# A change to a kernel

A Trainium2 kernel in Tile. Each change is traced through the code before it is run; then its result is given, and at the end why.

## The inputs

The reference program's inputs, by name, type and shape:

~~~text
x: float32 [4, 256, 56, 56]
L0_conv_w1: float32 [32, 256]
L0_conv_b1: float32 [32]
L0_conv_w2: float32 [32, 256]
L0_conv_b2: float32 [32]
L0_conv_w3: float32 [256, 256]
L0_conv_b3: float32 [256]
L0_conv_wp: float32 [2, 2]
L0_conv_bp: float32 [2]
L0_conv_bn1_g: float32 [34]
L0_conv_bn1_b: float32 [34]
L0_conv_bn1_m: float32 [34]
L0_conv_bn1_v: float32 [34]
L0_conv_cw1: float32 [32, 34]
L0_conv_bn2_g: float32 [32]
L0_conv_bn2_b: float32 [32]
L0_conv_bn2_m: float32 [32]
L0_conv_bn2_v: float32 [32]
L0_conv_cw2: float32 [32, 32]
L0_conv_cb2: float32 [32]
L1_attn_qkv_w: float32 [768, 256]
L1_attn_qkv_b: float32 [768]
L1_attn_proj_w: float32 [256, 256]
L1_attn_proj_b: float32 [256]
L1_ffn_attention_mask: float32 [8, 1, 1, 4096]
L1_ffn_wr: float32 [256, 1]
L1_ffn_br: float32 [1]
L1_ffn_w1: float32 [256, 1024]
L1_ffn_b1: float32 [1024]
L1_ffn_w2: float32 [1024, 256]
L1_ffn_b2: float32 [256]
~~~

## The kernel

This version passes the check below. Parts that the changes do not touch are left out, as marked.

~~~python
from contextlib import ExitStack
import concourse.bass as bass
import concourse.tile as tile
from concourse import mybir
from concourse._compat import with_exitstack
F32 = mybir.dt.float32
I32 = mybir.dt.int32
AF = mybir.ActivationFunctionType
ALU = mybir.AluOpType
AX = mybir.AxisListType
PSUM = bass.MemoryType.PSUM
DRAM = bass.MemoryType.DRAM
P = 128
NB = 4
C = 256
H = W = 56
HW = H * W
KS = 7
PAD = 3
KK = KS * KS
WP = W + 2 * PAD
REL = 32
SH = 8
BN_EPS = GN_EPS = 1e-5
LN_EPS = 1e-5
NH = 8
DH = 32
# ... lines 28 to 30 left out
TOPK = int(0.5 * HW) - 1
CH = 8 * W
NCH = HW // CH
NT = (HW + P - 1) // P
TB = 112
NTB = HW // TB
ROW_N = C + 4
SHIFTS = (28, 24, 20, 16, 12, 8, 4, 0)
COLS = (
# ... lines 40 to 46 left out
def view(t, offset, dims):
    return bass.AP(t.tensor, t.offset + offset, [list(t.ap[0])] + [list(d) for d in dims])
def bn_affine(nc, pool, par, n, eps, tag):
    s = pool.tile([n, 1], F32, tag=f"{tag}s", name=f"{tag}s")
    nc.scalar.activation(s, par[:, 3:4], AF.Sqrt, bias=eps)
    nc.vector.reciprocal(s, s)
    nc.vector.tensor_tensor(s, s, par[:, 0:1], ALU.mult)
    t = pool.tile([n, 1], F32, tag=f"{tag}t", name=f"{tag}t")
    nc.vector.tensor_tensor(t, s, par[:, 2:3], ALU.mult)
    nc.vector.tensor_tensor(t, par[:, 1:2], t, ALU.subtract)
    return s, t
ROW, COLUMN = 0, 1
SLOTS = (
    [(ki, 0, COLUMN, 4) for ki in range(KS)]
    + [(0, kj, ROW, 4) for kj in range(4, KS)]
# ... lines 62 to 93 stand in the diff
    dram = ctx.enter_context(tc.tile_pool(name="conv_dram", bufs=1, space=DRAM))
    x3d = dram.tile([NB, REL, NPL, PLANE], F32, name="x3d")
    a1d = dram.tile([NB, REL, HW], F32, name="a1d")
# ... lines 97 to 104 stand in the diff
    nc.scalar.dma_start(gavg, d["gavg"])
    w12 = const.tile([P, 2, 2 * REL], F32, name="w12")
    nc.scalar.dma_start(w12, d["w12T"].rearrange("(c p) o -> p c o", p=P))
    w3 = const.tile([P, 2, C], F32, name="w3")
    nc.scalar.dma_start(w3, d["w3T"].rearrange("(c p) o -> p c o", p=P))
    cw1 = const.tile([P, P], F32, name="cw1")
    nc.scalar.dma_start(cw1, d["cw1_diag"])
    cw1p = const.tile([8, P], F32, name="cw1p")
    nc.scalar.dma_start(cw1p, d["cw1_pos"])
    cw2 = const.tile([P, P], F32, name="cw2")
    nc.scalar.dma_start(cw2, d["cw2_diag"])
    turn = const.tile([P, 2, P], F32, name="turn")
    nc.scalar.dma_start(turn, d["turn"])
    same = const.tile([P, P], F32, name="same")
    nc.scalar.dma_start(same, d["same"])
    eps = const.tile([P, 1], F32, name="eps")
    nc.vector.memset(eps, GN_EPS)
# ... lines 122 to 145 stand in the diff
        mv = sp.tile([P, 2, 2], F32, tag="mv", name=f"mv{n}")
        ts = held.pop(("xa", n))
        for q in range(NCH):
            for c in range(2):
                ve.bn_stats(st[:, c, q], ts[q][:, c])
# ... lines 151 to 156 stand in the diff
        te.matmul(pm[:, 0:2], gavg, mv[:, :, 0], start=True, stop=True)
        yield
        gm = sp.tile([P, 2], F32, tag="gm", name=f"gm{n}")
        ve.tensor_copy(gm, pm[:, 0:2])
        dv = sp.tile([P, 2], F32, tag="dv", name=f"dv{n}")
        ve.tensor_tensor(dv, mv[:, :, 0], gm, ALU.subtract)
        ve.tensor_tensor(dv, dv, dv, ALU.mult)
        ve.tensor_tensor(dv, dv, mv[:, :, 1], ALU.add)
        pv = mm.tile([P, 512], F32, tag="mm", name=f"pv{n}")
        te.matmul(pv[:, 0:2], gavg, dv, start=True, stop=True)
        rs = sp.tile([P, 2], F32, tag="rs", name=f"rs{n}")
        se.activation(rs, pv[:, 0:2], AF.Sqrt, bias=eps)
        yield
        ve.reciprocal(rs, rs)
        sh = sp.tile([P, 2], F32, tag="sh", name=f"sh{n}")
        ve.scalar_tensor_tensor(sh, gm, -1.0, rs, ALU.mult, ALU.mult)
        held["norm", n] = sh, rs
# ... lines 174 to 196 stand in the diff
        less = pp.tile([8 * NS, 3 * FB4], F32, name="less")
# ... lines 198 to 206 stand in the diff
                at = b * FB4 + i * (W - PAD)
                src = bordersd[:, :, at : at + 1]
                nc.scalar.dma_start(
                    edge[:, b, :, :, i],
                    bass.AP(
                        src.tensor, src.offset,
# ... lines 213 to 245 stand in the diff
        f = slice(q * CH, (q + 1) * CH)
        at = f"{n}_{q}"
        t = held.pop(("xb", n, q))
        for c in range(2):
# ... lines 250 to 265 stand in the diff
        yield
        for g in range(2):
            pt = mm.tile([P, 512], F32, tag="mm", name=f"p3_{at}_{g}")
            for c in range(2):
                te.matmul(
                    pt[:, :CH], w3[:, c, g * P : (g + 1) * P], t[:, c],
                    start=c == 0, stop=c == 1,
# ... lines 273 to 343 stand in the diff
        return view(y[:pn], t * FB4 + PAD, [[W, (e - t) * RB], [1, INNER]])
# ... lines 345 to 357 stand in the diff
                a1[:pn].unsqueeze(1).to_broadcast([pn, m, RB, W]),
                bass.AP(
                    first.tensor, first.offset,
                    [list(first.ap[0]), [step, m], [WP, RB], [1, W]],
                ),
                ALU.subtract,
            )
        def bend(i):
            a, z = GROUPS[i]
            se.activation(y1[: size(a), a:z], y1[: size(a), a:z], AF.Relu)
        def hidden(t, e):
            p1 = p1s[t] = mm.tile([P, 512], F32, tag="mm", name=f"p1_{k}_{t}")
            n = (e - t) * RB * INNER
            te.matmul(
                p1[:, :n], cw1[: size(t)], inner(y1, t, e, size(t)),
                start=True, stop=border is None, skip_group_check=True,
            )
            if border is not None:
                te.matmul(
                    p1[:, :n], cw1p, inner(held.pop(("pos", k, t)), 0, e - t, 8),
                    start=False, stop=True, skip_group_check=True,
                )
# ... lines 380 to 388 stand in the diff
            t, e = HALVES[i]
            n = RB * 2 * PAD
            pn = size(t)
            be = p1s["placed", i] = yp.tile(
                [P, HALVES[0][1] * n], F32, tag="be", name=f"be_{k}_{i}", bufs=2
            )
            ve.scalar_tensor_tensor(
                be[:pn, : (e - t) * n], p1s.pop(("borders", i))[:pn, : (e - t) * n], s2[:pn],
                near[:pn, 1 if border is None else border, t * n : e * n],
                ALU.mult, ALU.add,
            )
        def bend_borders(i):
            t, e = HALVES[i]
            pn = size(t)
            n = RB * 2 * PAD
            se.activation(
                outer(y2, t, e, pn),
                p1s.pop(("placed", i))[:pn, : (e - t) * n].rearrange(
                    "p (r i w) -> p r i w", i=2, w=PAD
                ),
                AF.Relu,
# ... lines 410 to 417 stand in the diff
        def bend_more(t, e):
            p1 = p1s.pop(t)
            n = RB * INNER
            for a in range(t, e):
                pn = size(a)
                se.activation(
                    inner(y2, a, a + 1, pn),
                    p1[:pn, (a - t) * n : (a - t + 1) * n].rearrange("p (h w) -> p h w", w=INNER),
                    AF.Relu, bias=tb[:pn, a : a + 1], scale=s2[:pn],
                )
        def logits(t, e):
            p2 = p2s[t] = mm.tile([P, 2, 256], F32, tag="mm", name=f"p2_{k}_{t}")
# ... lines 430 to 433 left out
        def keep(t, e):
# ... lines 435 to 440 left out
        for i in range(4):
            yield "differ", i, differ, (i,)
            yield "bend", i, bend, (i,)
# ... lines 444 to 447 left out
        for i, pair in enumerate(pairs):
            yield "load_pos", 2 * i, load_pos, pair
            yield "hidden", 2 * i, hidden, pair
            yield "bend_more", 2 * i, bend_more, pair
            yield "logits", 2 * i, logits, pair
            yield "keep", 2 * i, keep, pair
    def softmax(k):
        lg = held["lg", k]
        z = zp.tile([P, 2, 256], F32, tag="z", name=f"z_{k}")
        mx = smp.tile([P, FB4], F32, tag="mx", name=f"mx_{k}")
        other = smp.tile([P, FB4], F32, tag="other", name=f"other_{k}", bufs=1)
        def begin():
            se.activation(z[:, :, :FB4], lg[:, 0:2], AF.Identity)
        def largest(*parts):
            for t, i, n in parts:
                m = z[: size(t), i : i + n, :FB4]
                ve.tensor_tensor(m, lg[: size(t), t : t + n], m, ALU.max)
        def split():
            se.activation(other, z[:, 1, :FB4], AF.Identity)
        def join():
            ve.tensor_tensor(mx, other, z[:, 0, :FB4], ALU.max)
        def turned(i):
            te.matmul(z[:, 1, :FB4], turn[:, i], mx, start=True, stop=True)
        def over_turned(i):
            ve.tensor_tensor(z[:, 1, :FB4] if i else mx, mx, z[:, 1, :FB4], ALU.max)
        def lower(a, e):
            pn = size(a)
            ve.tensor_tensor(
                lg[:pn, a:e], lg[:pn, a:e],
                z[:pn, 1:2, :FB4].to_broadcast([pn, e - a, FB4]), ALU.subtract,
            )
# ... lines 479 to 502 stand in the diff
        yield "split", 0, split, ()
        yield "join", 0, join, ()
        for i in range(2):
            yield f"turned_{i}", 0, turned, (i,)
            yield f"over_{i}", 0, over_turned, (i,)
        for i, part in enumerate(((0, 5), (5, 10), (10, 13))):
            yield f"lower_{i}", 0, lower, part
            yield f"exp_{i}", 0, exponents, part
        yield "add_up_0", 0, add_up, (0, 4)
        yield "add_up_1", 0, add_up, (4, NS)
        yield "gather", 0, gather, ()
        yield "spread", 0, spread, ()
# ... lines 515 to 521 stand in the diff
            e = exp[t] = exps.tile([P, FB4], F32, tag="exp", name=f"exp_{k}_{t}")
# ... lines 523 to 534 stand in the diff
        def add(t):
            done.append(t)
            if len(done) == 1:
                held["acc", k] = accp.tile([P, 512], F32, tag="acc", name=f"acc_{k}")
            acc = held["acc", k]
            pr = made.pop(t)
            for j in range(4):
                te.matmul(
                    acc[j * REL : (j + 1) * REL, : 2 * FB4], same[: size(t), :REL],
                    pr[: size(t), 2 * j : 2 * j + 2], start=len(done) == 1,
                    stop=len(done) == NS, skip_group_check=True,
                )
        def divide():
            o = smp.tile([P, 2, FB4], F32, tag="o", name=f"o_{k}")
            ve.tensor_tensor(
                o, held.pop(("acc", k))[:, : 2 * FB4].rearrange("p (s f) -> p s f", s=2),
                held.pop(("rz", k)).unsqueeze(1).to_broadcast([P, 2, FB4]), ALU.mult,
            )
            held["o", k] = o
        def more():
            nc.gpsimd.tensor_tensor(xr, xr, held.pop(("o", k)), ALU.add)
        def store():
# ... lines 557 to 582 stand in the diff
            step, rank = AT[name]
            parts.setdefault(k * ROUND + step + late, []).append((rank, do, of))
# ... lines 585 to 595 stand in the diff
            if r - 1 in plan:
                n, q = plan[r - 1]
                if q < 0:
                    held["xa", n] = [load(n, q) for q in range(3)]
                else:
                    held["xb", n, q] = load(n, q)
        for make, first in ((relation, "differ"), (softmax, "begin"), (values, "weights")):
            k, off = divmod(step - AT[first][0], ROUND)
            if off == 0 and 0 <= k < nk:
                enter(k, make)
        for _, do, of in sorted(parts.pop(step, []), key=lambda p: p[0]):
            do(*of)
        side = [s for s in side if next(s, held) is not held]
    assert not parts and not side
class InOrder:
    def __init__(self, tc, engine):
        self.tc, self.engine = tc, engine
    def __getattr__(self, name):
        of = getattr(self.engine, name)
        return lambda *a, **k: self.tc.keep_in_program_order(of(*a, **k))
NP = DH * (DH - 1) // 2
NF = 512
# ... lines 618 to 624 stand in the diff
    tp = ctx.enter_context(tc.tile_pool(name="t", bufs=2))
    lnp = ctx.enter_context(tc.tile_pool(name="attn_ln", bufs=2))
    outp = ctx.enter_context(tc.tile_pool(name="attn_out", bufs=2))
    tkp = ctx.enter_context(tc.tile_pool(name="tokens", bufs=2))
    slp = ctx.enter_context(tc.tile_pool(name="select", bufs=1))
    mm = ctx.enter_context(tc.tile_pool(name="attn_mm", bufs=2, space=PSUM))
    accp = ctx.enter_context(tc.tile_pool(name="attn_acc", bufs=2, space=PSUM))
    sm = ctx.enter_context(tc.tile_pool(name="attn_sm", bufs=2, space=PSUM))
    inner = ctx.enter_context(ExitStack())
    xnp = inner.enter_context(tc.tile_pool(name="xn", bufs=2))
    kp = inner.enter_context(tc.tile_pool(name="k", bufs=3))
    php = inner.enter_context(tc.tile_pool(name="phi", bufs=2))
    cp = inner.enter_context(tc.tile_pool(name="coef", bufs=2))
    stp = inner.enter_context(tc.tile_pool(name="sums", bufs=1))
    qp = inner.enter_context(tc.tile_pool(name="q", bufs=2))
    ve, te, se, sy = (
        InOrder(tc, e) for e in (nc.vector, nc.tensor, nc.scalar, nc.sync)
    )
    par = const.tile([P, len(COLS)], F32, name="apar")
# ... lines 644 to 653 left out
    pairs = const.tile([P, NF], F32, name="pairs")
# ... lines 655 to 659 left out
    own = const.tile([P, 4, DH], F32, name="own")
# ... lines 661 to 665 left out
    mean_w = const.tile([P, P], F32, name="amean")
    nc.vector.memset(mean_w, 1.0 / C)
    eps = const.tile([P, 1], F32, name="aeps")
# ... lines 669 to 673 left out
    before = const.tile([TB, TB], F32, name="before")
# ... lines 675 to 688 left out
    xns, held, later = {}, {}, []
    def load(b, q, tag):
        t = tp.tile([P, 2, CH], F32, tag=tag, name=f"{tag}{b}_{q}")
        sy.dma_start(
            t, xs[b, :, q * CH : (q + 1) * CH].rearrange("(c p) f -> p c f", p=P)
        )
        return t
    def normalise(b, q):
        t = load(b, q, "t")
        yield
        p = sm.tile([P, 512], F32, tag="sm", name=f"mean_{b}_{q}")
        for c in range(2):
            te.matmul(p[:, :CH], mean_w, t[:, c], start=c == 0, stop=c == 1)
        xc = xns[b][:, :, q * CH : (q + 1) * CH]
        ve.tensor_tensor(xc, t, p[:, :CH].unsqueeze(1).to_broadcast([P, 2, CH]), ALU.subtract)
        sq = lnp.tile([P, 2, CH], F32, tag="sq", name=f"sq_{b}_{q}", bufs=1)
        se.activation(sq, xc, AF.Square)
        yield
        n = CH // 4
        p = sm.tile([P, 512], F32, tag="sm", name=f"var_{b}_{q}")
        for c in range(2):
            for j, r in enumerate(QUARTERS):
                te.matmul(
                    p[r, :n], mean_w[:, :DH], sq[:, c, j * n : (j + 1) * n],
                    start=c == 0, stop=c == 1, skip_group_check=True,
                )
        var = lnp.tile([P, n], F32, tag="var", name=f"var_{b}_{q}")
        ve.tensor_copy(var, p[:, :n])
        yield
        rs = lnp.tile([P, CH], F32, tag="rs", name=f"rs_{b}_{q}")
        r = lnp.tile([P, 4], F32, tag="dev", name=f"dev_{b}_{q}")
        sy.dma_start(
            r[:112],
            bass.AP(var.tensor, var.offset, [[var.ap[0][0] * DH, 4], [4, 28], [1, 4]]),
        )
        yield
        yield
        se.activation(r[:112], r[:112], AF.Sqrt, bias=eps[:112])
        yield
        ve.reciprocal(r[:112], r[:112])
        flat = dram.tile([1, CH], F32, tag="flat4", name=f"flat_{b}_{q}")
        sy.dma_start(flat.rearrange("r (a w) -> (r a) w", w=4), r[:112])
        sy.dma_start(rs, flat.to_broadcast([P, CH]))
        yield
        yield
        ve.tensor_tensor(xc, xc, rs.unsqueeze(1).to_broadcast([P, 2, CH]), ALU.mult)
    def keys(b, g):
        xn = xns[b]
        accs = accp.tile([P, 512], F32, tag="acc", name=f"accs_{b}_{g}")
        accq = accp.tile([P, 512], F32, tag="acc", name=f"accq_{b}_{g}")
        held["sums", b, g] = accs, accq
        vs, kts = {}, {}
        size = lambda m: min(P, HW - m * P)
# ... lines 742 to 763 left out
        def features(m):
            mn = size(m)
            kT = kts.pop(m)
            p = [
                mm.tile([P, 2, 512], F32, tag="mm", name=f"pf{i}_{b}_{g}_{m}") for i in range(2)
# ... lines 769 to 778 left out
        def add(m, phi):
            mn = size(m)
            v, ls = vs.pop(m), lss[m % NKV]
            first, last = m == 0, m == NT - 1
# ... lines 783 to 801 left out
        waiting = None
        for m in range(NT):
            phi = features(m)
            if waiting:
                add(*waiting)
# ... lines 807 to 812 left out
        add(*waiting)
    def coefficients(b, g):
        at = f"{b}_{g}"
# ... lines 816 to 822 left out
        line = cp.tile([P, 1], F32, tag="line", name=f"line_{at}")
# ... lines 824 to 875 left out
        gram, line = held["form", b, g]
# ... lines 877 to 895 left out
    def queries(b):
        def add(q, g, k, phi):
            cf, cd = held["coef", b, g]
            if k == 0:
                held["acc"] = accp.tile([P, 512], F32, tag="acc", name=f"acc_{b}_{q}_{g}")
            acc = held["acc"]
# ... lines 902 to 916 left out
        waiting = None
        for q in range(NCH):
            for g in range(2):
# ... lines 920 to 924 left out
                for k in range(FB):
                    qT = held["q", b, q][0]
                    p = [
                        mm.tile([P, 2, 512], F32, tag="mm", name=f"pg{k}{i}_{b}_{q}_{g}")
# ... lines 929 to 936 left out
                    for i in range(2):
                        se.activation(
                            phi[:, 2 * i : 2 * i + 2, :CH], p[i][:, :, :CH], AF.Square,
                            bias=unit[:, int(k == FB - 1) : int(k == FB - 1) + 1],
                        )
                    if waiting:
                        add(*waiting)
                    waiting = q, g, k, phi
                    yield
        add(*waiting)
    def divide(b, q, g, av):
# ... lines 948 to 968 left out
        for h, to in enumerate(QUARTERS):
# ... lines 970 to 977 left out
    def tokens_out(b, q, both):
        t = load(b, q, "tr")
        if q == 0:
            held["rows", b] = slp.tile([TB, NTB, ROW_N], F32, tag="rows", name=f"rows_{b}")
            held["w", b] = slp.tile([TB, NTB], F32, tag="w", name=f"w_{b}", bufs=2)
        rows = held["rows", b][:, q * 4 : q * 4 + 4]
# ... lines 984 to 1006 left out
        dev = tkp.tile([TB, 4], F32, tag="dev", name=f"devt_{b}_{q}")
# ... lines 1008 to 1035 left out
    def select(b):
        rows, w = held.pop(("rows", b)), held.pop(("w", b))
# ... lines 1038 to 1077 left out
            sums = slp.tile([NTB, TB], F32, tag="blocks", name=f"blocks{name}_{b}")
# ... lines 1079 to 1084 left out
        more, equal = small(NTB, "more"), small(NTB, "equal")
# ... lines 1086 to 1091 left out
        te.matmul(p, ones, per, start=True, stop=True)
# ... lines 1093 to 1108 left out
        to = small(NTB, "to", I32)
        ve.tensor_copy(to, place)
        ve.tensor_tensor(rows[:, :, C], w, more, ALU.mult)
        own_at = rows.bitcast(I32)[:, :, C + 1]
        ve.tensor_scalar(own_at, number, float(b * HW), None, ALU.add)
        yield
        for m in range(NTB):
            nc.gpsimd.indirect_dma_start(
                us[b], bass.IndirectOffsetOnAxis(ap=to[:, m : m + 1], axis=0), rows[:, m], None
            )
            if m % 2:
                yield
    def aside():
        later[:] = [s for s in later if next(s, held) is not held]
    def run(steps):
        for _ in steps:
# ... lines 1125 to 1135 stand in the diff
        for g in range(2):
            run(keys(b, g))
            later.append(coefficients(b, g))
            aside()
        later.append(project(b, 0))
        for _ in range(5):
            aside()
        run(queries(b))
    inner.close()
    fp = ctx.enter_context(tc.tile_pool(name="ffn", bufs=2))
    w1 = fp.tile([P, 2, FF], F32, name="w1", bufs=1)
    sy.dma_start(w1, d["ffn_w1"].rearrange("(c p) o -> p c o", p=P))
# ... lines 1148 to 1151 left out
    blocks = (TOPK + TB - 1) // TB
    parts = [(b, m, min(4, blocks - m)) for b in range(NB) for m in range(0, blocks, 4)]
    def fetch(i):
        b, m, k = parts[i]
        rows = fp.tile([TB, 4, ROW_N], F32, tag="rows", name=f"frows_{i}", bufs=3)
# ... lines 1157 to 1160 left out
    def turn(i):
        k = parts[i][2]
        rows = held["part", i]
        p = mm.tile([P, 2, 512], F32, tag="mm", name=f"ft_{i}")
# ... lines 1165 to 1173 left out
    def first(i):
# ... lines 1175 to 1178 left out
            p = mm.tile([P, 2, 512], F32, tag="mm", name=f"ph_{i}_{f}")
# ... lines 1180 to 1190 left out
    def second(i):
        k = parts[i][2]
        rows, h = held.pop(("part", i)), held.pop(("h", i))
# ... lines 1194 to 1200 left out
            p = accp.tile([P, 2, C], F32, tag="acc", name=f"py_{i}_{m}")
# ... lines 1202 to 1225 left out
    for i in range(len(parts) + 1):
        if i < len(parts):
            turn(i)
        if i:
            run(second(i - 1))
        if i + 2 < len(parts):
            while later and parts[i + 2][0] == NB - 1:
                aside()
            fetch(i + 2)
        if i < len(parts):
            run(first(i))
    while later:
        aside()
def tile_hybrid(tc: tile.TileContext, d, out: bass.AP):
# ... lines 1240 to 1247 stand in the diff
    n = np.arange(NP)
    eye = np.eye(DH, dtype=np.float32)
    pairs = np.zeros((DH, NF), np.float32)
    pairs[i, n] = pairs[j, n] = 1
# ... lines 1252 to 1257 left out
    rest_to[:DH, :NF] = -0.5 * pairs
# ... lines 1259 to 1263 left out
    own = np.zeros((P, 4, DH), np.float32)
    own[np.arange(P), np.arange(P) // DH] = 1
    return {
        "pairs": np.tile(pairs, (4, 1)),
# ... lines 1268 to 1273 left out
def layouts(inputs):
# ... lines 1275 to 1302 left out
        return np.pad(lin, PAD, mode="reflect")
    def places(i, j):
# ... lines 1305 to 1307 left out
    loc_from = np.zeros((NS, 4, 2, 3 * FB4), np.float32)
    for t, (ki, kj, way, taps) in enumerate(SLOTS):
# ... lines 1310 to 1312 left out
    cw1 = c("cw1")
    return {
# ... lines 1315 to 1324 left out
        "same": np.tile(np.eye(REL, dtype=np.float32), (4, 4)),
# ... lines 1326 to 1365 left out
~~~

## The check

Each version is built for the chip and then run in the instruction-level simulator with its race detector on. The run must end, and the outputs must be finite and agree with the reference within bounds. A version can fail by a data race, a semaphore race, a deadlock, NaN or inf, wrong values, a read of memory that it has not written, or a refusal by the build. The simulator fills memory that was never written with NaN and refuses most reads of bytes that still belong to an earlier tile. Tile gives a tile its slot at its first write; tiles of one tag take their slots in the order in which the code first writes them, while other ready work may be reordered; a deadlock over slots is found when the kernel is built.

## Change 1, to the kernel above

~~~diff
--- before.py
+++ after.py
@@ -62,32 +62,34 @@
     + [(ki, 4, COLUMN, 3) for ki in range(4, KS)]
 )
 NS = len(SLOTS)
+ORDER = [0, 1, 2, 3, 4, 5, 6, 10, 11, 12, 7, 8, 9]
 POOLS = [1, 3, 5, 7, 9]
-OURS = [t for t in range(NS) if t not in POOLS]
+OURS = [i for i in range(NS) if i not in POOLS]
 GROUPS = [(0, 4), (4, 7), (7, 10), (10, 13)]
 HALVES = [(0, 10), (10, 13)]
 INNER = W - 2 * PAD
 RB = 4
 ROUND = 14
+KEPT = 12
+RING = KEPT + 3
+QUADS = (H + 2 * PAD + 3) // 4
 FB4 = RB * W
 AT = {
-    "load_relation": (-14, 0), "load_values": (14, 0),
-    "differ": (-4, 9), "bend": (-2, 8), "load_pos": (-3, 0), "hidden": (0, 6),
-    "borders_0": (0, 9), "place_borders_0": (1, 5), "bend_borders_0": (2, 2),
-    "borders_1": (9, 7), "place_borders_1": (10, 5), "bend_borders_1": (11, 5),
-    "bend_more": (1, 6), "logits": (3, 5), "keep": (4, 5),
-    "begin": (16, 8), "largest_0": (17, 7), "largest_1": (19, 7), "split": (20, 7),
-    "join": (21, 7), "turned_0": (22, 1), "over_0": (22, 7), "turned_1": (23, 4),
-    "over_1": (23, 7), "lower_0": (23, 7), "exp_0": (24, 8), "lower_1": (25, 7),
-    "exp_1": (26, 8), "lower_2": (25, 7), "exp_2": (26, 8), "add_up_0": (26, 8),
-    "add_up_1": (27, 8), "gather": (28, 7), "spread": (29, 7), "invert": (29, 8),
-    "weights": (27, 2), "ours": (28, 3), "add_ours": (29, 4), "pools": (27, 3),
-    "add_pools": (30, 4), "divide": (42, 0), "more": (42, 0), "store": (46, 0),
+    "load_relation": (-13, 0), "load_first": (24, 0), "load_values": (29, 0), "differ": (-4, 7),
+    "bend": (3, 4), "load_pos": (0, 0), "hidden": (6, 5), "borders_0": (6, 4),
+    "place_borders_0": (7, 3), "bend_borders_0": (8, 3), "borders_1": (12, 4),
+    "place_borders_1": (13, 3), "bend_borders_1": (14, 3), "bend_more": (7, 5), "logits": (10, 3),
+    "keep": (10, 4), "begin": (23, 7), "largest_0": (24, 0), "largest_1": (26, 2), "split": (28, 4),
+    "join": (28, 8), "turned_0": (29, 8), "over_0": (30, 5), "turned_1": (30, 9), "over_1": (31, 3),
+    "lower_0": (31, 7), "exp_0": (32, 3), "lower_1": (33, 9), "exp_1": (34, 1), "lower_2": (33, 0),
+    "exp_2": (34, 1), "add_up_0": (34, 6), "add_up_1": (34, 7), "gather": (35, 0),
+    "spread": (35, 9), "invert": (36, 9), "weights": (32, 7), "ours": (34, 0), "add_ours": (35, 5),
+    "pools": (33, 2), "add_pools": (38, 1), "divide": (48, 9), "more": (49, 0), "store": (55, 6),
 }
 PLANE = WP * WP
 NPL = SH + 1
 @with_exitstack
-def conv_layer(ctx: ExitStack, tc: tile.TileContext, d, xs: bass.AP):
+def conv_layer(ctx: ExitStack, tc: tile.TileContext, d, xs: bass.AP, ln0: bass.AP):
     nc = tc.nc
     x = d["x"]
     const = ctx.enter_context(tc.tile_pool(name="conv_const", bufs=1))
@@ -97,8 +99,19 @@
     posd = dram.tile([8, NS, 3 * FB4], F32, name="posd")
     bordersd = dram.tile([8, NS, 3 * FB4], F32, name="bordersd")
     insided = dram.tile([8, NS], F32, name="insided")
+    ve, te, se, sy = (
+        InOrder(tc, e) for e in (nc.vector, nc.tensor, nc.scalar, nc.sync)
+    )
+    whole_image = lambda a, n: a[n].rearrange("(c p) f -> p c f", p=P)
+    chunk = lambda q: slice(q * CH, (q + 1) * CH)
+    opening = ctx.enter_context(ExitStack())
+    x0 = opening.enter_context(tc.tile_pool(name="first", bufs=1, side="right")).tile(
+        [P, 2, HW], F32, name="x0"
+    )
+    for q in range(NCH):
+        sy.dma_start(x0[:, :, chunk(q)], whole_image(x, 0)[:, :, chunk(q)])
     par = const.tile([P, len(COLS)], F32, name="par")
-    nc.sync.dma_start(par, d["par"])
+    nc.scalar.dma_start(par, d["par"])
     pposs = const.tile([8 * NS, 7], F32, name="pposs")
     nc.scalar.dma_start(pposs, d["par_pos"])
     gavg = const.tile([P, P], F32, name="gavg")
@@ -122,24 +135,20 @@
     col = lambda name: par[:, COL[name] : COL[name] + 1]
     s1, t1 = bn_affine(nc, const, par[:, 0:4], P, eps, "bn1")
     s2, t2 = bn_affine(nc, const, par[:, 4:8], P, eps, "bn2")
+    sp1, tp1 = bn_affine(nc, const, pposs, 8 * NS, eps[: 8 * NS], "bnp")
     sh12 = const.tile([P, 1], F32, name="sh12")
     nc.vector.tensor_scalar(sh12[:REL], s1[:REL], col("b1")[:REL], t1[:REL], ALU.mult, ALU.add)
     nc.vector.tensor_scalar(
         sh12[REL : 2 * REL], s1[REL : 2 * REL], col("b2")[REL : 2 * REL], None, ALU.mult
     )
-    mm = ctx.enter_context(tc.tile_pool(name="mm", bufs=3, space=PSUM))
+    mm = ctx.enter_context(tc.tile_pool(name="mm", bufs=4, space=PSUM))
     xqp = ctx.enter_context(tc.tile_pool(name="xq", bufs=3))
     sp = ctx.enter_context(tc.tile_pool(name="pre_small", bufs=2))
     stp = ctx.enter_context(tc.tile_pool(name="stag", bufs=1))
-    ve, te, se, sy = (
-        InOrder(tc, e) for e in (nc.vector, nc.tensor, nc.scalar, nc.sync)
-    )
     held = {}
     def load(n, q):
         t = xqp.tile([P, 2, CH], F32, tag="xq", name=f"xq{n}_{q}")
-        sy.dma_start(
-            t, x[n].rearrange("(c p) f -> p c f", p=P)[:, :, q * CH : (q + 1) * CH]
-        )
+        sy.dma_start(t, whole_image(x, n)[:, :, chunk(q)])
         return t
     def statistics(n):
         st = sp.tile([P, 2, NCH, 6], F32, tag="st", name=f"st{n}")
@@ -151,6 +160,7 @@
             if len(ts) < NCH:
                 ts.append(load(n, len(ts)))
             yield
+        yield
         for c in range(2):
             ve.bn_aggr(mv[:, c], st[:, c].rearrange("p q s -> p (q s)"))
         pm = mm.tile([P, 512], F32, tag="mm", name=f"pm{n}")
@@ -174,23 +184,27 @@
     def whole(steps):
         for _ in steps:
             pass
-    held["xa", 0] = [load(0, q) for q in range(3)]
+    held["xa", 0] = [x0[:, :, chunk(q)] for q in range(NCH)]
     tb = const.tile([P, NS], F32, name="tb")
     near = const.tile([P, 3, NS * RB * 2 * PAD], F32, name="near")
-    with tc.tile_pool(name="pos", bufs=1) as pp:
-        loc = pp.tile([8 * NS, 2, 2, 3 * FB4], F32, name="loc")
-        nc.scalar.dma_start(
-            loc[:, :, 0], d["loc_at"].unsqueeze(0).to_broadcast([8 * NS, 2, 3 * FB4])
-        )
-        for j in range(2):
-            nc.scalar.dma_start(loc[j * 4 * NS : (j + 1) * 4 * NS, :, 1], d["loc_from"])
+    pp = opening.enter_context(tc.tile_pool(name="pos", bufs=1))
+    loc = pp.tile([8 * NS, 2, 2, 3 * FB4], F32, name="loc")
+    nc.scalar.dma_start(
+        loc[:, :, 0], d["loc_at"].unsqueeze(0).to_broadcast([8 * NS, 2, 3 * FB4])
+    )
+    for j in range(2):
+        nc.scalar.dma_start(loc[j * 4 * NS : (j + 1) * 4 * NS, :, 1], d["loc_from"])
+    whole(statistics(0))
+    def positions():
         pl = pp.tile([8 * NS, 2, 3 * FB4], F32, name="pl")
         ve.tensor_scalar(pl, loc[:, 0], pposs[:, 4:5], None, ALU.mult)
+        yield
         ve.scalar_tensor_tensor(pl, loc[:, 1], pposs[:, 5:6], pl, ALU.mult, ALU.add)
+        yield
         ve.tensor_scalar(pl, pl, pposs[:, 6:7], None, ALU.add)
-        sp1, tp1 = bn_affine(nc, const, pposs, 8 * NS, eps[: 8 * NS], "bnp")
         cen = pp.tile([8 * NS, 3 * FB4], F32, name="cen")
         ve.tensor_tensor(cen, pl[:, 0], pl[:, 1], ALU.subtract)
+        yield
         se.activation(cen, cen, AF.Relu, bias=tp1, scale=sp1)
         inside = pp.tile([8 * NS, 1], F32, name="inside")
         ve.tensor_copy(inside, cen[:, FB4 + W // 2 : FB4 + W // 2 + 1])
@@ -198,9 +212,11 @@
         ve.tensor_scalar(less, cen, inside, None, ALU.subtract)
         for j in range(2):
             r = slice(j * 4 * NS, (j + 1) * 4 * NS)
+            nc.sync.dma_start(insided.rearrange("(g j) t -> j t g", j=2)[j], inside[r])
             nc.scalar.dma_start(bordersd.rearrange("(g j) t f -> j t g f", j=2)[j], cen[r])
-            nc.scalar.dma_start(posd.rearrange("(g j) t f -> j t g f", j=2)[j], less[r])
-            nc.scalar.dma_start(insided.rearrange("(g j) t -> j t g", j=2)[j], inside[r])
+            nc.sync.dma_start(posd.rearrange("(g j) t f -> j t g f", j=2)[j], less[r])
+        at8 = pp.tile([8, NS], F32, name="at8")
+        nc.sync.dma_start(at8, insided)
         edge = pp.tile([8, 3, NS, RB, 2, PAD], F32, name="edge")
         for b in range(3):
             for i in range(2):
@@ -213,33 +229,19 @@
                         [list(src.ap[0]), list(src.ap[1]), [W, RB], [1, PAD]],
                     ),
                 )
-        at8 = pp.tile([8, NS], F32, name="at8")
-        nc.scalar.dma_start(at8, insided)
-        whole(statistics(0))
+        for _ in range(10):
+            yield
         pt = mm.tile([P, 512], F32, tag="mm", name="pinside")
         te.matmul(pt[:, :NS], cw1p, at8, start=True, stop=True)
         ve.tensor_scalar(tb, pt[:, :NS], s2, t2, ALU.mult, ALU.add)
+        n = NS * RB * 2 * PAD
         for b in range(3):
             pt = mm.tile([P, 512], F32, tag="mm", name=f"pnear{b}")
-            n = NS * RB * 2 * PAD
             te.matmul(
                 pt[:, :n], cw1p, edge[:, b].rearrange("p t h i w -> p (t h i w)"),
                 start=True, stop=True,
             )
             ve.tensor_scalar(near[:, b], pt[:, :n], s2, t2, ALU.mult, ALU.add)
-    ap = ctx.enter_context(tc.tile_pool(name="a12", bufs=3))
-    x3p = ctx.enter_context(tc.tile_pool(name="x3", bufs=2))
-    xrp = ctx.enter_context(tc.tile_pool(name="xr", bufs=3))
-    lp = ctx.enter_context(tc.tile_pool(name="logits", bufs=3))
-    yp = ctx.enter_context(tc.tile_pool(name="y", bufs=2))
-    prod = ctx.enter_context(tc.tile_pool(name="prod", bufs=4))
-    smp = ctx.enter_context(tc.tile_pool(name="soft", bufs=2))
-    exps = ctx.enter_context(tc.tile_pool(name="exps", bufs=2, space=PSUM))
-    accp = ctx.enter_context(tc.tile_pool(name="acc", bufs=1, space=PSUM))
-    zp = ctx.enter_context(tc.tile_pool(name="z", bufs=1, space=PSUM))
-    y1 = yp.tile([P, NS, FB4], F32, name="y1", bufs=1)
-    y2 = yp.tile([P, NS, FB4], F32, name="y2", bufs=1)
-    blocks = [(n, b) for n in range(NB) for b in range(H // RB)]
     second = slice(REL, 2 * REL)
     def planes(n, q):
         sh, rs = held["norm", n]
@@ -250,16 +252,21 @@
             se.activation(
                 t[:, c], t[:, c], AF.Identity, bias=sh[:, c : c + 1], scale=rs[:, c : c + 1]
             )
+        issue = [sy, se] if n == 0 and q < 2 else [sy]
         yield
         pt = mm.tile([P, 512], F32, tag="mm", name=f"p12_{at}")
         for c in range(2):
             te.matmul(pt[: 2 * REL, :CH], w12[:, c], t[:, c], start=c == 0, stop=c == 1)
         yield
-        a1 = stp.tile([REL, CH], F32, tag="a1s", name=f"a1s{at}")
+        pool = pp if (n, q) == (0, 1) else stp
+        a1 = pool.tile([REL, CH], F32, tag="a1s", name=f"a1s{at}")
         se.activation(a1, pt[:REL, :CH], AF.Identity, bias=sh12[:REL], scale=s1[:REL])
-        stag = stp.tile([P, 3, 8, WP], F32, tag="stag", name=f"stag{at}")
+        over, under = PAD * (q == 0), PAD * (q == NCH - 1)
+        n_rows = over + 8 + under
+        stag = pool.tile([P, 3, 8 + PAD, WP], F32, tag="stag", name=f"stag{at}")
+        own = slice(over, over + 8)
         se.activation(
-            stag[second, 2, :, PAD : PAD + W],
+            stag[second, 2, own, PAD : PAD + W],
             pt[second, :CH].rearrange("p (h w) -> p h w", w=W),
             AF.Identity, bias=sh12[second], scale=s1[second],
         )
@@ -273,71 +280,125 @@
                 )
             yield
             ve.tensor_scalar(
-                stag[:, g, :, PAD : PAD + W],
+                stag[:, g, own, PAD : PAD + W],
                 pt[:, :CH].rearrange("p (h w) -> p h w", w=W),
                 col(f"b3_{g}"), None, ALU.add,
             )
-        rows = stag[:, :2].rearrange("p a h w -> p (a h) w")
-        for r in (rows, stag[second, 2]):
+        for r in (stag[:, :2], stag[second, 2:]):
             for i in range(PAD):
                 for to, of in ((i, 2 * PAD - i), (WP - 1 - i, WP - 1 - 2 * PAD + i)):
-                    se.activation(r[:, :, to : to + 1], r[:, :, of : of + 1], AF.Identity)
+                    se.activation(
+                        r[:, :, own, to : to + 1], r[:, :, own, of : of + 1], AF.Identity
+                    )
+            for i in range(over):
+                se.activation(r[:, :, i], r[:, :, 2 * PAD - i], AF.Identity)
+            for i in range(under):
+                se.activation(r[:, :, 8 + i], r[:, :, 6 - i], AF.Identity)
             yield
-        yield
-        sy.dma_start(a1d[n, :, f], a1)
-        places = [(slice(0, 8), slice(PAD + 8 * q, PAD + 8 * q + 8))]
-        for i in range(1, PAD + 1):
-            if q == 0:
-                places.append((slice(i, i + 1), slice(PAD - i, PAD - i + 1)))
-            if q == NCH - 1:
-                places.append((slice(7 - i, 8 - i), slice(PAD + H - 1 + i, PAD + H + i)))
-        to_planes = x3d[n].rearrange("l s (h w) -> l s h w", w=WP)
-        for of, to in places:
-            for g in range(2):
-                sy.dma_start(
-                    to_planes[:, 4 * g : 4 * g + 4, to].rearrange("l s h w -> s l (h w)"),
-                    stag[:, g, of].rearrange("p h w -> p (h w)"),
-                )
-            sy.dma_start(to_planes[:, SH, to], stag[second, 2, of])
+        for _ in range(1 if n == 0 and q < 2 else 3):
+            yield
+        at = (PAD + 8 * q - over) * WP
+        to = x3d[n, :, :, at : at + n_rows * WP]
+        pairs = [
+            (to[:, SH], stag[second, 2, :n_rows].rearrange("p h w -> p (h w)")),
+            (a1d[n, :, f], a1),
+        ]
+        for g in range(2):
+            pairs.append((
+                to[:, 4 * g : 4 * g + 4].rearrange("l s f -> s l f"),
+                stag[:, g, :n_rows].rearrange("p h w -> p (h w)"),
+            ))
+        for i, (to, of) in enumerate(pairs):
+            issue[i % len(issue)].dma_start(to, of)
+    for q in range(2):
+        held["xb", 0, q] = x0[:, :, chunk(q)]
+    starts = [planes(0, 0), planes(0, 1), positions()]
+    while starts:
+        starts = [s for s in starts if next(s, held) is not held]
+    opening.close()
+    ap = ctx.enter_context(tc.tile_pool(name="a12", bufs=2))
+    x3p = ctx.enter_context(tc.tile_pool(name="x3", bufs=2))
+    xrp = ctx.enter_context(tc.tile_pool(name="xr", bufs=3))
+    lp = ctx.enter_context(tc.tile_pool(name="logits", bufs=3))
+    yp = ctx.enter_context(tc.tile_pool(name="y", bufs=2))
+    prod = ctx.enter_context(tc.tile_pool(name="prod", bufs=4))
+    smp = ctx.enter_context(tc.tile_pool(name="soft", bufs=2))
+    lnp = ctx.enter_context(tc.tile_pool(name="ln0", bufs=1))
+    mean_w = const.tile([P, P], F32, name="mean_w")
+    nc.vector.memset(mean_w, 1.0 / C)
+    lneps = const.tile([P, 1], F32, name="lneps")
+    nc.vector.memset(lneps, LN_EPS)
+    exps = ctx.enter_context(tc.tile_pool(name="exps", bufs=2, space=PSUM))
+    accp = ctx.enter_context(tc.tile_pool(name="acc", bufs=1, space=PSUM))
+    zp = ctx.enter_context(tc.tile_pool(name="z", bufs=1, space=PSUM))
+    y1s = [yp.tile([P, NS, FB4], F32, name=f"y1_{i}", bufs=1) for i in range(2)]
+    y2 = yp.tile([P, NS, FB4], F32, name="y2", bufs=1)
+    xc = x3p.tile([P, SH, RING, WP], F32, name="xc", bufs=1)
+    ac = ap.tile([P, 1, RING, WP], F32, name="ac", bufs=1)
+    blocks = [(n, b) for n in range(NB) for b in range(H // RB)]
     quarters = lambda a, n, j: a[n].rearrange("(l j s) f -> j l s f", j=4, s=2)[j]
-    def shifted(n, b, c, w, which):
-        for way, t, rows in ((COLUMN, c, RB + 2 * PAD), (ROW, w, RB)):
+    def rows_kept(n, quads, ring, which, issue):
+        todo, quads = [], list(quads)
+        while quads:
+            at = (QUADS * n + quads[0]) * 4 % KEPT
+            m = min(len(quads), (KEPT - at) // 4)
+            rows = min(4 * m, WP - 4 * quads[0])
+            todo.append((at, 4 * quads[0], rows))
+            quads = quads[m:]
+        for at, r, rows in list(todo):
+            if at == 0:
+                todo.append((KEPT, r, min(rows, RING - KEPT)))
+        for at, r, rows in todo:
             for g in range(4):
-                off = b * RB * WP + (g * WP if way == ROW else g)
-                size = rows * WP - (0 if way == ROW else g)
-                sy.dma_start(
-                    t[g * REL : (g + 1) * REL].rearrange("p s h w -> p s (h w)")[:, :, :size],
-                    x3d[n, :, which, off : off + size],
-                )
-    def patch(c, w, t, which):
+                size = rows * WP - g
+                issue[g % len(issue)].dma_start(
+                    ring[g * REL : (g + 1) * REL].rearrange("p s h w -> p s (h w)")[
+                        :, :, at * WP : at * WP + size
+                    ],
+                    x3d[n, :, which, r * WP + g : r * WP + g + size],
+                )
+    def rows_shifted(n, b, w, which, issue):
+        for g in range(4):
+            off = (b * RB + g) * WP
+            issue[g % len(issue)].dma_start(
+                w[g * REL : (g + 1) * REL].rearrange("p s h w -> p s (h w)"),
+                x3d[n, :, which, off : off + RB * WP],
+            )
+    def patch(k, ring, w, t, which):
         ki, kj, way, taps = SLOTS[t]
-        a = w if way == ROW else c
-        r = 0 if way == ROW else ki
+        n, b = blocks[k]
+        a = w if way == ROW else ring
+        r = 0 if way == ROW else (4 * (QUADS * n + b) + ki) % KEPT
         return a[: taps * REL, which, r : r + RB, kj : kj + W]
+    def load_first(k):
+        n, b = blocks[k]
+        rows_kept(n, [b + 2 if b else 0], xc, slice(0, SH), [sy])
     def load_values(k):
         n, b = blocks[k]
-        xc = x3p.tile([P, SH, RB + 2 * PAD, WP], F32, tag="xc", name=f"xc_{k}")
+        if b == 0:
+            rows_kept(n, (1, 2), xc, slice(0, SH), [sy])
         xw = x3p.tile([P, SH, RB, WP], F32, tag="xw", name=f"xw_{k}")
-        shifted(n, b, xc, xw, slice(0, SH))
+        rows_shifted(n, b, xw, slice(0, SH), [sy])
         xr = xrp.tile([P, 2, FB4], F32, tag="xr", name=f"xr_{k}")
         for j in range(4):
             sy.dma_start(
                 xr[j * REL : (j + 1) * REL],
                 quarters(x, n, j)[:, :, b * FB4 : (b + 1) * FB4],
             )
-        held["x", k] = xc, xw, xr
+        held["x", k] = xw, xr
     def load_relation(k):
         n, b = blocks[k]
-        ac = ap.tile([P, 1, RB + 2 * PAD, WP], F32, tag="ac", name=f"ac_{k}")
-        aw = ap.tile([P, 1, RB, WP], F32, tag="aw", name=f"aw_{k}")
-        shifted(n, b, ac, aw, slice(SH, NPL))
+        issue = [sy, se] if k == 0 else [sy]
         a1 = ap.tile([P, RB, W], F32, tag="a1", name=f"a1_{k}")
         src = a1d[n, :, b * FB4 : (b + 1) * FB4]
-        sy.dma_start(
+        issue[-1].dma_start(
             a1.rearrange("p h w -> p (h w)"),
             bass.AP(src.tensor, src.offset, [[0, 4], [HW, REL], [1, FB4]]),
         )
-        held["a", k] = ac, aw, a1
+        rows_kept(n, [b + 2] if b else range(3), ac, slice(SH, NPL), issue)
+        aw = ap.tile([P, 1, RB, WP], F32, tag="aw", name=f"aw_{k}")
+        rows_shifted(n, b, aw, slice(SH, NPL), issue)
+        held["a", k] = aw, a1
     size = lambda t: SLOTS[t][3] * REL
     pairs = [(t, min(t + 2, NS)) for t in range(0, NS, 2)]
     def inner(y, t, e, pn):
@@ -345,13 +406,14 @@
     def outer(y, t, e, pn):
         return view(y[:pn], t * FB4, [[W, (e - t) * RB], [W - PAD, 2], [1, PAD]])
     def relation(k):
-        ac, aw, a1 = held.pop(("a", k))
+        aw, a1 = held.pop(("a", k))
         border = {0: 0, H // RB - 1: 2}.get(blocks[k][1])
+        y1 = y1s[k % 2]
         p1s, p2s = {}, {}
         def differ(i):
             a, z = GROUPS[i]
             m, pn = z - a, size(a)
-            first = patch(ac, aw, a, 0)
+            first = patch(k, ac, aw, a, 0)
             step = 1 if SLOTS[a][2] == ROW else WP
             nc.gpsimd.tensor_tensor(
                 y1[:pn, a:z].rearrange("p t (h w) -> p t h w", w=W),
@@ -380,9 +442,8 @@
         def borders(i):
             t, e = HALVES[i]
             p1 = p1s["borders", i] = mm.tile([P, 512], F32, tag="mm", name=f"pb_{k}_{i}")
-            n = RB * 2 * PAD
             te.matmul(
-                p1[:, : (e - t) * n], cw1[: size(t)], outer(y1, t, e, size(t)),
+                p1[:, : (e - t) * RB * 2 * PAD], cw1[: size(t)], outer(y1, t, e, size(t)),
                 start=True, stop=True,
             )
         def place_borders(i):
@@ -410,8 +471,8 @@
             )
         def load_pos(t, e):
             if border is not None:
-                pos = yp.tile([8, 2, FB4], F32, tag="pos", name=f"pos_{k}_{t}", bufs=3)
-                sy.dma_start(
+                pos = yp.tile([8, 2, FB4], F32, tag="pos", name=f"pos_{k}_{t}", bufs=2)
+                se.dma_start(
                     pos[:, : e - t], posd[:, t:e, border * FB4 : (border + 1) * FB4]
                 )
                 held["pos", k, t] = pos
@@ -479,24 +540,22 @@
         def exponents(a, e):
             se.activation(lg[: size(a), a:e], lg[: size(a), a:e], AF.Exp)
         def add_up(a, e):
-            if a == 0:
-                held["zz", k] = zp.tile([P, 2, 256], F32, tag="zz", name=f"zz_{k}")
             for t in range(a, e):
                 j = t % 4
                 te.matmul(
-                    held["zz", k][j * REL : (j + 1) * REL, 0, :FB4], same[: size(t), :REL],
+                    z[j * REL : (j + 1) * REL, 0, :FB4], same[: size(t), :REL],
                     lg[: size(t), t], start=t < 4, stop=t + 4 >= NS, skip_group_check=True,
                 )
         def gather():
             zs = held["zs", k] = smp.tile([P, FB4], F32, tag="zs", name=f"zs_{k}")
-            se.activation(zs, held["zz", k][:, 0, :FB4], AF.Identity)
+            se.activation(zs, z[:, 0, :FB4], AF.Identity)
         def spread():
             te.matmul(
-                held["zz", k][:, 1, :FB4], same, held.pop(("zs", k)), start=True, stop=True
+                z[:, 1, :FB4], same, held.pop(("zs", k)), start=True, stop=True
             )
         def invert():
             rz = held["rz", k] = smp.tile([P, FB4], F32, tag="rz", name=f"rz_{k}")
-            ve.reciprocal(rz, held.pop(("zz", k))[:, 1, :FB4])
+            ve.reciprocal(rz, z[:, 1, :FB4])
         yield "begin", 0, begin, ()
         yield "largest_0", 0, largest, ((2, 0, 2), (4, 0, 2), (6, 0, 2))
         yield "largest_1", 0, largest, ((8, 0, 2), (10, 0, 2), (12, 1, 1))
@@ -515,7 +574,7 @@
         yield "invert", 0, invert, ()
     def values(k):
         n, b = blocks[k]
-        xc, xw, xr = held.pop(("x", k))
+        xw, xr = held.pop(("x", k))
         lg = held.pop(("lg", k))
         exp, made, done = {}, {}, []
         def weights(t):
@@ -523,12 +582,12 @@
             se.activation(e[: size(t)], lg[: size(t), t], AF.Identity)
         def product(t):
             pn = size(t)
-            ours = t in OURS
+            ours = ORDER.index(t) in OURS
             w = exp.pop(t)[:pn] if ours else lg[:pn, t]
             pr = made[t] = prod.tile([P, SH, FB4], F32, tag="pr", name=f"pr_{k}_{t}")
             (ve if ours else nc.gpsimd).tensor_tensor(
                 pr[:pn].rearrange("p s (h w) -> p s h w", w=W),
-                patch(xc, xw, t, slice(0, SH)),
+                patch(k, xc, xw, t, slice(0, SH)),
                 w.rearrange("p (h w) -> p h w", w=W).unsqueeze(1).to_broadcast([pn, SH, RB, W]),
                 ALU.mult,
             )
@@ -557,26 +616,55 @@
             f = slice(b * FB4, (b + 1) * FB4)
             for j in range(4):
                 sy.dma_start(quarters(xs, n, j)[:, :, f], xr[j * REL : (j + 1) * REL])
-        for i, t in enumerate(OURS):
-            yield "weights", OURS[i - 1] + 1 if i else 0, weights, (t,)
-            yield "ours", t, product, (t,)
-            yield "add_ours", t, add, (t,)
-        for t in POOLS:
-            yield "pools", t, product, (t,)
-            yield "add_pools", t, add, (t,)
+        for i, at in enumerate(OURS):
+            of = (ORDER[at],)
+            yield "weights", OURS[i - 1] + 1 if i else 0, weights, of
+            yield "ours", at, product, of
+            yield "add_ours", at, add, of
+        for at in POOLS:
+            of = (ORDER[at],)
+            yield "pools", at, product, of
+            yield "add_pools", at, add, of
         yield "divide", 0, divide, ()
         yield "more", 0, more, ()
         yield "store", 0, store, ()
-    for q in range(2):
-        held["xb", 0, q] = load(0, q)
-    for q in range(2):
-        whole(planes(0, q))
-    held["xb", 0, 2] = load(0, 2)
+    def ready(q):
+        t = lnp.tile([P, 2, CH], F32, tag="t", name=f"lt_{q}")
+        sy.dma_start(t, whole_image(xs, 0)[:, :, chunk(q)])
+        for _ in range(4):
+            yield
+        p = mm.tile([P, 512], F32, tag="mm", name=f"lmean_{q}")
+        for c in range(2):
+            te.matmul(p[:, :CH], mean_w, t[:, c], start=c == 0, stop=c == 1)
+        yield
+        for c in range(2):
+            ve.tensor_tensor(t[:, c], t[:, c], p[:, :CH], ALU.subtract)
+        yield
+        dev = lnp.tile([P, CH], F32, tag="dev", name=f"ldev_{q}")
+        se.activation(dev, t[:, 0], AF.Square)
+        sq = lnp.tile([P, CH], F32, tag="sq", name=f"lsq_{q}")
+        se.activation(sq, t[:, 1], AF.Square)
+        yield
+        p = mm.tile([P, 512], F32, tag="mm", name=f"lvar_{q}")
+        for c, a in enumerate((dev, sq)):
+            te.matmul(p[:, :CH], mean_w, a, start=c == 0, stop=c == 1)
+        yield
+        se.activation(dev, p[:, :CH], AF.Sqrt, bias=lneps)
+        yield
+        for i in range(4):
+            r = slice(i * CH // 4, (i + 1) * CH // 4)
+            ve.reciprocal(dev[:, r], dev[:, r])
+            yield
+        nc.gpsimd.tensor_tensor(t, t, dev.unsqueeze(1).to_broadcast([P, 2, CH]), ALU.mult)
+        yield
+        yield
+        sy.dma_start(ln0.rearrange("(c p) f -> p c f", p=P)[:, :, chunk(q)], t)
     nk = len(blocks)
     plan = {q - 4: (0, q) for q in range(2, NCH)}
     for n in range(1, NB):
         first = max((n - 1) * (H // RB), NCH - 4)
         plan.update({first + 1 + q: (n, q) for q in range(-1, NCH)})
+    layer_norm = {2 * q + 8: q for q in range(NCH)}
     parts = {}
     def enter(k, make):
         for name, late, do, of in make(k):
@@ -585,11 +673,16 @@
     side = []
     for step in range(-ROUND, nk * ROUND + AT["store"][0] + 1):
         r, at = divmod(step, ROUND)
-        for name, do in (("load_relation", load_relation), ("load_values", load_values)):
+        for name, do in (
+            ("load_relation", load_relation), ("load_first", load_first),
+            ("load_values", load_values),
+        ):
             k, off = divmod(step - AT[name][0], ROUND)
             if off == 0 and 0 <= k < nk:
                 do(k)
         if at == 0:
+            if r in layer_norm:
+                side.append(ready(layer_norm[r]))
             if r - 2 in plan:
                 n, q = plan[r - 2]
                 side.append(statistics(n) if q < 0 else planes(n, q))
@@ -618,7 +711,9 @@
 FB = NF // P
 LS = 2 * DH + 1
 @with_exitstack
-def attn_ffn_layers(ctx: ExitStack, tc: tile.TileContext, d, xs: bass.AP, us, out: bass.AP):
+def attn_ffn_layers(
+    ctx: ExitStack, tc: tile.TileContext, d, xs: bass.AP, ln0: bass.AP, us, out: bass.AP
+):
     nc = tc.nc
     const = ctx.enter_context(tc.tile_pool(name="attn_const", bufs=1))
     dram = ctx.enter_context(tc.tile_pool(name="attn_dram", bufs=3, space=DRAM))
@@ -1125,11 +1220,8 @@
             aside()
     xns[0] = xnp.tile([P, 2, HW], F32, tag="xn", name="xn_0")
     for q in range(NCH):
-        later.append(normalise(0, q))
-        for _ in range(2):
-            aside()
-    while later:
-        aside()
+        f = slice(q * CH, (q + 1) * CH)
+        sy.dma_start(xns[0][:, :, f], ln0.rearrange("(c p) f -> p c f", p=P)[:, :, f])
     for b in range(NB):
         if b + 1 < NB:
             xns[b + 1] = xnp.tile([P, 2, HW], F32, tag="xn", name=f"xn_{b + 1}")
@@ -1240,8 +1332,9 @@
     with tc.tile_pool(name="scratch", bufs=1, space=DRAM) as dram:
         xs = dram.tile([NB, C, HW], F32, name="xs")
         us = [dram.tile([HW, ROW_N], F32, name=f"us{b}") for b in range(NB)]
-        conv_layer(tc, d, xs)
-        attn_ffn_layers(tc, d, xs, us, out)
+        ln0 = dram.tile([C, HW], F32, name="ln0")
+        conv_layer(tc, d, xs, ln0)
+        attn_ffn_layers(tc, d, xs, ln0, us, out)
 def pair_constants():
     import numpy as np
     i, j = np.triu_indices(DH, 1)
~~~

### Trace

1. Hunks in the diff's order.
- Constants: `ORDER`, `KEPT = 12`, `RING = 15`, `QUADS = 16`, a new `AT`.
- Opening: `x0` in a right-hand pool; `par` moves queue; `sp1, tp1` are made earlier.
- PSUM: `mm` goes to 4 bufs, and tag `zz` folds into `z`.
- `statistics`: one more yield. `positions()` becomes a generator using `pp`.
- `planes`: `stag` has 11 rows, with `pp` for chunk (0, 1).
- Rings `xc` and `ac`; two `y1` tiles.
- `load_pos`: issued by `se`, tag `pos` cut from `bufs=3` to `bufs=2`.
- `values`: walks `ORDER`. New `ready(q)` writes `ln0`, which the attention part loads.

2. PSUM banks. `mm` 4, `exps` 2, `acc` 1 and `z` 1 make 8, as many as exist. The shared `z` has `z[:, 0]` overwritten by `add_up_0` at (34, 6), after `join` read it at (28, 8). `lower_2` reads `z[:, 1]` at (33, 0). The start flag clears bits, not data, in the touched quadrants (the Trainium skill's PSUM page), so later terms at t >= 4 still accumulate. `spread` at (35, 9) follows `gather` at (35, 0). `invert` at (36, 9) precedes the next block's `begin` at 37. This closes.

3. SBUF in the main phase, rounded up to 32 bytes. Constants without `par`: 10784. `xq` 10752, `pre_small` 1024, `stag` 1792 + 8192 = 9984. `a12`: 2 * (896 + 992) + 3744 = 7520. `x3`: 2 * 7936 + 29760 = 45632. `xr` 5376; `logits` 3 * 11648 = 34944. `y`: 3 * 11648 + 2 * 960 + 2 * 1792 = 40448. `prod` 28672, `soft` 9856, `ln0` 7168. The sum is 212160 against about 208 KiB (about 212,800), leaving about 650 bytes for `par`. The length of `COLS` is left out, so the exact total stays open, but `par` would need over 150 columns to break it. A third `pos` buffer would cost 1792 bytes, which is more than remains.

4. Ring `xc`. Does `load_first(k)` overwrite rows that block k-1 has yet to read? It runs at 24 + 14k, which is step 38 relative to k-1, and replaces that block's first quad. Only slots 0 to 3 (ki 0 to 3) read it. Their products run at 34 (`ours` 0), 34 (`pools` 1), 36 (`ours` 2) and 36 (`pools` 3), so all are written earlier. At an image change `load_values` at relative step 43 replaces quads 14 and 15. The last column products, `ORDER` positions 8 and 9, run at 42. Positions 10 to 12 are ROW and read `xw`. The largest start r = 11 reads rows 11 to 14, and `todo.append((KEPT, r, min(rows, RING - KEPT)))` fills 12 to 14. For quad 15 two rows are loaded, and block 13 needs exactly rows 52 to 61. This closes.

5. Writers of `x3d`. Chunks 0 and 1 cover rows 0 to 18 before the loop. `load_relation(2)` at step 15 needs rows 16 to 19. `planes(0, 2)` enters at step 0, and its yields put the DMAs at step 10. The writer comes first.

6. `values` over `exps` (2 slots). `weights` run at 32, 33, 35, 37, 39, 41, 43, 44 and the consumers at 34, 36, 38, 40, 42, 44, 45, 46. The tightest case is step 44: `ours` has rank 0 and `weights` rank 7, so the slot is free. `exp_0` at (32, 3) precedes `weights` at (32, 7). Closed.

7. Tag `pos`. `yield "load_pos", 2 * i, load_pos, pair` with `"load_pos": (0, 0)` gives steps 0, 2, 4, 6 and so on. `"hidden": (6, 5)` gives 6, 8, 10. Block 0 has `border = 0`, so `load_pos` really loads. Do two slots suffice?
- Step 0: `pos_0_0` takes slot 0.
- Step 2: `pos_0_2` takes slot 1.
- Step 4, rank 0: `pos_0_4` needs a slot. Its first write is this `se.dma_start(`.
- The first reader to free a slot is `hidden(0, 2)`, at step 6, rank 5.
So the third load must wait for a matmul written later. By itself that is only a wait, if the matmul can run.

8. Can `hidden(0, 2)` run while `se` stands at the third load? Its own `y1` input, slots 0 and 1, comes from `bend(0)` at step 3, ahead of the load. `te` is also an `InOrder` wrapper, however. At step 6 `borders_0` has rank 4 and precedes `hidden` at rank 5. It reads `outer(y1, t, e, size(t))` with `HALVES[0] = (0, 10)`, so it needs `bend(1)` (slots 4 to 6) and `bend(2)` (slots 7 to 9). `"bend": (3, 4)` puts these at (4, 4) and (5, 4), and both are `se.activation`. They are written after the third load at (4, 0), on the same wrapper `se`, which applies `keep_in_program_order` to DMA starts and activations alike.

9. The cycle in full: `pos_0_4` on `se` waits for a slot that `hidden(0, 2)` frees. `hidden(0, 2)` on `te` stands behind `borders(0)`. `borders(0)` waits for `bend(1)` and `bend(2)`. Those stand on `se` behind the load of `pos_0_4`. Could another access free a slot? `held.pop(("pos", k, t))` in `hidden` is the only reader of `pos`. Could block 0 use the other `y1`? `y1 = y1s[k % 2]` is the same tile in `differ`, `bend` and `borders`, so the read after write stays.

10. The preceding code as a comparison of counts: loads at -3, -1, 1 and `hidden` at 0, with 3 slots on `sy`. The third load was written after the first `hidden`. Here four loads (steps 0, 2, 4, 6) are written before the first `hidden`, with two slots.

11. Remaining places. `y2` slots are rewritten by `bend_borders_0` of the next block at relative step 22, while `logits` read slots 0 to 9 by 18. This closes. `lg` with 3 slots: last read at 46, next first write at or after 52. `opening.close()` comes after every generator in `starts` has ended. `ready(q)` enters at rounds 8 to 20; `store` of block 2q+1 is at 14(2q+1) + 55 = 28q + 69, before 28q + 112. `ln0` is written for all seven chunks before attention loads it.

12. Weighing. The rings, PSUM sharing and `ln0` close. The slot cycle in `pos` is met at block 0, needs no particular timing, and rests on printed lines: two slots, two in-order engines and the `AT` ranks. The one reservation is whether the order kept for `se` binds DMA starts together with activations; the wrapper applies it to both. The forecast is a deadlock over slots, found at build.

Verdict before the run: it deadlocks (chance of passing: 8 in 100).

### Result

The version deadlocked.

~~~text
DeadlockException: Deadlock detected!
Tile pos_0_4_393 (needed by I-394, InstDMACopy from kernel.py::708) is waiting for a slot of tag 'pos' of pool 'y' (bufs=2); all of that tag's slots are held by pos_0_0_361, pos_0_2_383.
If the tiles on a line above must be live at the same time, raise bufs= for their tag or give some of them another tag.
  line 1455, in kernel: with tile.TileContext(nc) as tc:
~~~

## Trying a fix

Steps 7 to 9 found it: `pos_0_4_393`, written on `se` at step 4, finds both slots of `pos` held by `pos_0_0_361` and `pos_0_2_383`, before their readers. `"load_pos": (0, 0)` leads `hidden` by six steps; each load must follow `hidden` two pairs back.

~~~diff
--- before.py
+++ after.py
@@ -77,5 +77,5 @@
 AT = {
     "load_relation": (-13, 0), "load_first": (24, 0), "load_values": (29, 0), "differ": (-4, 7),
-    "bend": (3, 4), "load_pos": (0, 0), "hidden": (6, 5), "borders_0": (6, 4),
+    "bend": (3, 4), "load_pos": (4, 0), "hidden": (6, 5), "borders_0": (6, 4),
     "place_borders_0": (7, 3), "bend_borders_0": (8, 3), "borders_1": (12, 4),
     "place_borders_1": (13, 3), "bend_borders_1": (14, 3), "bend_more": (7, 5), "logits": (10, 3),
~~~

Load i is now written at step 4 + 2i. It reuses the slot whose reader, `hidden` i - 2, stands at 2 + 2i, and its own reader follows at 6 + 2i. The spacing also holds from block 13 to 14: step 200 needs the reader at 198. Space and both queues stay as changed, with two buffers enough. The remaining risk is a second fault behind the deadlock, in the rings, PSUM slots or the nearly full SBUF, whose recount found none. Chance of passing: 80 in 100.

The patched version passed the check.

The run confirms that two `pos` slots suffice once the loads move, and that nothing else fails the check; the patched version was not run on a chip. The patch cures the fault. It gives up lead: a load stands two steps before its reader, not six. The cause's "each load must follow `hidden` two pairs back" is too strong: the load may stand before that reader if the `se` instructions that the reader needs stand before the load.

## Why change 1 failed

The deciding rule is from the code and the check's terms: a first write without a free slot waits, and a wrapped engine keeps its program order. The reader that would free the slot must therefore need nothing queued on that engine behind the waiting write.

Before the change the loads stood on `sy`, with no bend behind them. They had three slots, and their steps, not the slot count, put the third load after the first `hidden`.

On a chip. The build stops while the instructions are being ordered, so no program exists and nothing reaches a chip.

The trace in hindsight. Steps 7 to 9 decided it, and they hold. The doubt in step 12, whether `se` orders DMA starts together with activations, is likely settled by the deadlock, and the passing run, with the loads moved but still on `se`, agrees with that.

Step 11 is false in "last read at 46". Of the instructions that read `lg` that late, `weights` is last at 44 and the `pools` products at 42; the `ours` products at 46 read the `exps` copy. The slot conclusion stands, since 44 is also before 52.

Step 3 left the width of `par` open. The patched version leaves the SBUF tiles as the change made them, and it builds, so the space suffices.

To carry over. When a change alters the engine, the steps or the `bufs` of loads that an in-order engine issues, find each load that is written before the reader that frees its slot. Then check that whatever frees a slot needs nothing queued on that engine behind the waiting load.
